# A change to a kernel

A Trainium2 kernel in raw Bass. Each change is traced through the code before it is run; then its result is given, and at the end why.

## The inputs

From the reference program:

~~~python
kernel_name = 'mk_vit_tower_d2_tok_img1024_r4_66972a'
~~~

The reference program's inputs, by name, type and shape:

~~~text
x: float32 [64, 3, 96, 96]
L0_tok_cls_token: float32 [1, 1, 256]
L0_tok_cls_pos_embedding: float32 [1, 1, 256]
L0_tok_ln1_g: float32 [768]
L0_tok_ln1_b: float32 [768]
L0_tok_W: float32 [768, 256]
L0_tok_bias: float32 [256]
L0_tok_ln2_g: float32 [256]
L0_tok_ln2_b: float32 [256]
L0_attn_wq: float32 [256, 256]
L0_attn_bq: float32 [256]
L0_attn_wk: float32 [256, 256]
L0_attn_bk: float32 [256]
L0_attn_wv: float32 [256, 256]
L0_attn_bv: float32 [256]
L0_attn_wp: float32 [256, 256]
L0_attn_bp: float32 [256]
L0_ffn_w1: float32 [1024, 256]
L0_ffn_conv_w: float32 [1024, 1, 3]
L0_ffn_conv_b: float32 [1024]
L0_ffn_w2: float32 [256, 1024]
L1_attn_Wq: float32 [256, 256]
L1_attn_bq: float32 [256]
L1_attn_Wk: float32 [256, 256]
L1_attn_bk: float32 [256]
L1_attn_Wv: float32 [256, 256]
L1_attn_bv: float32 [256]
L1_attn_Wo: float32 [256, 256]
L1_attn_bo: float32 [256]
L1_attn_rel_bias: float32 [257, 16]
L1_ffn_Wr: float32 [256, 16]
L1_ffn_br: float32 [16]
L1_ffn_W1: float32 [16, 256, 512]
L1_ffn_b1: float32 [16, 512]
L1_ffn_W2: float32 [16, 512, 256]
L1_ffn_b2: float32 [16, 256]
~~~

## The kernel

This version passes the check below. Parts that the changes do not touch are left out, as marked.

~~~python
from contextlib import ExitStack
import numpy as np
import concourse.bass as bass
from concourse import mybir
F32 = mybir.dt.float32
BF16 = mybir.dt.bfloat16
U32 = mybir.dt.uint32
I32 = mybir.dt.int32
ALU = mybir.AluOpType
ACT = mybir.ActivationFunctionType
AX = mybir.AxisListType
P = 128
B, C, IMG, PATCH = 64, 3, 96, 16
HP = IMG // PATCH
NP = HP * HP
T = NP + 1
D = 256
FP = C * PATCH * PATCH
KF = FP // P
H, DH = 16, 16
QH = 64 // DH
FH = 1024
MH = FH // P
E, EH = 16, 512
EPS = 1e-5
MAGIC = 1.5 * 2.0 ** 23
NI = 8
NB = B // NI
CTX = 2
ITERS = NB // CTX
NT = NI * T
J = 3
R = (NT + J - 1) // J
NTP = J * R
NPB = NI * NP
RP = NPB // J
NPAIR = NI // 2
HT = H * T
GH = 3
G = 6
GK = GH * T
PR = 64 + T
Y0 = 2 * PR
DV = DH + 1
COLS = NB * J
PAIRS = 2 * B * T
TILES = (PAIRS + E * (P - 1)) // P
SLOTS = TILES * P
NROWS = SLOTS + P
class Bag:
    pass
def phase(nc, fn, *args):
    with ExitStack() as c:
        used = []
        def sem(name):
            used.append(c.enter_context(nc.semaphore(name)))
            return used[-1]
        fn(nc, c, sem, *args)
        numbers = sorted(s.num for s in used)
        with nc.Block() as block:
            @block.gpsimd
            def _(g):
                start = 0
                for i in range(1, len(numbers) + 1):
                    if i == len(numbers) or numbers[i] != numbers[i - 1] + 1:
                        g.sem_clear(range(numbers[start], numbers[i - 1] + 1))
                        start = i
def group_col(g):
    return GK * g if g < G - 1 else HT - GK
def build(nc, d, out):
    h0 = nc.dram_tensor("tokens_d", (B * T + P, D), F32, kind="Internal").ap()
    base_d = nc.dram_tensor("base_d", (COLS, R, D), F32, kind="Internal").ap()
    xs_d = nc.dram_tensor("xs_d", (NROWS, D), F32, kind="Internal").ap()
    os_d = nc.dram_tensor("os_d", (NROWS, D), F32, kind="Internal").ap()
    b1_d = nc.dram_tensor("b1_d", (3, E * EH), BF16, kind="Internal").ap()
    b2_d = nc.dram_tensor("b2_d", (3, E * D), BF16, kind="Internal").ap()
    with ExitStack() as ctx:
        def sb(name, shape, dt=F32):
            return ctx.enter_context(nc.sbuf_tensor(name, shape, dt))
        k = Bag()
        k.ident = sb("ident", [P, P])
        k.ident_bf = sb("ident_bf", [P, P], BF16)
        k.ones = sb("ones", [P, P])
        k.xn = sb("xn", [R, COLS, D])
        k.logits = sb("logits", [R, COLS, E])
        k.ps = ctx.enter_context(nc.psum_tensor("ps", [P, 8, 512], F32))
        with ExitStack() as tower_ctx:
            def sbt(name, shape, dt=F32):
                return tower_ctx.enter_context(nc.sbuf_tensor(name, shape, dt))
            k.half = sbt("half", [P, J])
            k.attn = []
            for l in range(2):
                a = Bag()
                a.w = sbt(f"attn_w{l}", [P, 4, 2, D])
                a.qb, a.kb, a.vb = (sbt(f"attn_{n}b{l}", [P, 2]) for n in "qkv")
                a.ob = sbt(f"attn_ob{l}", [P, D])
                a.bias = sbt(f"score_bias{l}", [P, HT])
                k.attn.append(a)
            k.rot = sbt("rot", [P, P])
            k.cos, k.sin = sbt("cos", [P, T]), sbt("sin", [P, T])
            k.head_mask = sbt("head_mask", [P, QH])
            k.value_mask = sbt("value_mask", [GK, H])
            k.w1 = sbt("w1", [P, 2, FH], BF16)
            k.w2 = sbt("w2", [P, MH, D], BF16)
            k.wunit = sbt("wunit", [P, 2])
            k.conv = sbt("conv", [P, MH, 4])
            k.wr = sbt("wr", [P, 2, E])
            k.br = sbt("br", [P, E])
            phase(nc, setup_embed, d, k, h0, xs_d, os_d, b1_d, b2_d)
            phase(nc, tower, k, h0, base_d)
        phase(nc, experts, d, k, base_d, xs_d, os_d, b1_d, b2_d, out)
def setup_embed(nc, ctx, sem, d, k, h0, xs_d, os_d, b1_d, b2_d):
    def sb(name, shape, dt=F32):
        return ctx.enter_context(nc.sbuf_tensor(name, shape, dt))
    wp = sb("wp", [P, KF, D])
# ... lines 116 to 119 left out
    out_bias = sb("out_bias", [RP, D])
    g2, b2, pos = sb("g2", [RP, D]), sb("b2", [RP, D]), sb("pos", [RP, J, D])
    cls, cls_pos = sb("cls", [B, D]), sb("cls_pos", [B, D])
    zero = sb("zero", [P, D])
    rel_rev = sb("rel_rev", [P, H, T])
    wt = [sb("w1_raw", [P, 2 * FH]), sb("w2_raw", [P, MH * D])]
    wq = [sb("w1_round", [P, 2 * FH]), sb("w2_round", [P, MH * D])]
    wsum, wscale = sb("wsum", [P, 2]), sb("wscale", [P, 2])
    eb = [sb("eb1", [E, EH]), sb("eb2", [E, D])]
    ebr = [sb("eb1_rest", [E, EH]), sb("eb2_rest", [E, D])]
    ebp = [[sb(f"eb{n + 1}_part{i}", [E, (EH, D)[n]], BF16) for i in range(3)] for n in range(2)]
    loads = [
        (k.ident[:, :], d.ident), (wp[:, :, :], d.W.rearrange("(k p) n -> p k n", p=P)),
        (g1[:, :], d.ln1_g), (b1[:, :], d.ln1_b), (bias_row[:, :], d.tok_bias.unsqueeze(0)),
        (g2[:, :], d.ln2_g.unsqueeze(0).broadcast_to([RP, D])), (b2[:, :], d.ln2_b.unsqueeze(0).broadcast_to([RP, D])),
        (pos[:, :, :], d.pos), (cls[:, :], d.cls.unsqueeze(0).broadcast_to([B, D])),
# ... lines 136 to 149 left out
    loaded, rel_loaded, filled = sem("loaded"), sem("rel_loaded"), sem("filled")
# ... lines 151 to 156 left out
    with nc.Block() as block:
        @block.sync
        def _(sp):
            for dst, src in loads:
                sp.dma_start(dst, src).then_inc(loaded, 16)
            sp.wait_ge(rel_clear, 1)
            rel = bass.AP(d.relT.tensor, 128 - (T - 1), [[1, T], [2 * 128 + 1, H], [1, T]])
            for o in (0, 64):
                sp.dma_start(rel_rev[o:o + T, :, :], rel).then_inc(rel_loaded, 16)
            sp.wait_ge(const_set, 5)
            sp.dma_start(h0[B * T:B * T + P, :], zero[:, :]).then_inc(filled, 16)
            sp.dma_start(xs_d.rearrange("(a p) n -> p a n", p=P),
                         zero[:, :].unsqueeze(1).broadcast_to([P, NROWS // P, D])).then_inc(filled, 16)
            sp.dma_start(os_d[SLOTS:NROWS, :], zero[:, :]).then_inc(filled, 16)
            sp.wait_ge(cls_done, 1)
            sp.dma_start(h0[0:B * T, :].rearrange("(b t) n -> b t n", t=T)[:, 0, :], cls[:, :]).then_inc(filled, 16)
            for n, dst in enumerate((b1_d, b2_d)):
                for i in range(3):
                    sp.wait_ge(split, 5 * n + (1, 3, 5)[i])
                    sp.dma_start(dst[i, :].rearrange("(e n) -> e n", e=E), ebp[n][i][:, :]).then_inc(split_out, 16)
            sp.wait_ge(filled, 16 * 4)
            sp.wait_ge(split_out, 16 * 6)
        @block.gpsimd
        def _(g):
            g.memset(rel_rev[:, :, :], 0.0).then_inc(rel_clear, 1)
            g.memset(k.ones[:, :], 1.0).then_inc(const_set, 1)
            g.memset(mean_w[:, :], 1.0 / FP).then_inc(const_set, 1)
            g.memset(zero[:, :], 0.0).then_inc(const_set, 1)
            g.memset(k.half[:, :], -0.5).then_inc(const_set, 1)
            g.wait_ge(rel_loaded, 32)
            rr = rel_rev[:, :, :]
            back = bass.AP(rr.tensor, T - 1, [list(rr.ap[0]), [T, H], [-1, T]])
            g.tensor_copy(k.attn[1].bias[:, :].rearrange("p (h t) -> p h t", h=H), back).then_inc(rel_done, 1)
        @block.vector
        def _(v):
            v.wait_ge(loaded, 16 * len(loads))
            v.tensor_copy(k.ident_bf[:, :], k.ident[:, :]).then_inc(const_set, 1)
            for i in range(KF):
                v.tensor_scalar(wc[:, i, 0:D], wp[:, i, :], g1[:, i:i + 1], None, ALU.mult).then_inc(gained, 1)
            v.memset(wc[:, :, D:D + 1], 1.0).then_inc(gained, 1)
            v.tensor_add(cls[:, :], cls[:, :], cls_pos[:, :]).then_inc(cls_done, 1)
            v.tensor_tensor(pos[:, :, :], pos[:, :, :], b2[:, :].unsqueeze(1).broadcast_to([RP, J, D]), ALU.add)\
                .then_inc(pos_done, 1)
            for n in range(2):
                v.tensor_reduce(wsum[:, n:n + 1], wt[n][:, :], AX.X, ALU.add, apply_absolute_value=True)\
                    .then_inc(wsum_done, 1)
            v.wait_ge(mean_mm, 1)
            v.tensor_tensor(wc[:, :, 0:D], wc[:, :, 0:D], k.ps[:, 0, 0:D].unsqueeze(1).broadcast_to([P, KF, D]),
                            ALU.subtract).then_inc(centred, 1)
            v.wait_ge(bias_mm, 1)
            v.tensor_copy(out_bias[:, :], k.ps[0:RP, 1, 0:D]).then_inc(centred, 1)
            v.wait_ge(wsum_mm, 1)
            v.tensor_scalar(wsum[:, :], k.ps[:, 2, 0:2], 1.0 / (D * FH), 1e-5, ALU.mult, ALU.max).then_inc(wq_step, 1)
            v.wait_ge(wq_step, 1)
            v.reciprocal(wscale[:, :], wsum[:, :]).then_inc(wq_step, 1)
            v.wait_ge(wq_step, 2)
            v.reciprocal(k.wunit[:, :], wscale[:, :]).then_inc(wq_step, 1)
            for n, dst in enumerate((k.w1[:, :, :], k.w2[:, :, :])):
                v.tensor_scalar(wq[n][:, :], wt[n][:, :], wscale[:, n:n + 1], MAGIC, ALU.mult, ALU.add)\
                    .then_inc(wq_step, 1)
                v.wait_ge(wq_step, 4 + 3 * n)
                v.tensor_scalar(wq[n][:, :], wq[n][:, :], MAGIC, -1.0, ALU.subtract, ALU.max).then_inc(wq_step, 1)
                v.wait_ge(wq_step, 5 + 3 * n)
                v.tensor_scalar(dst.rearrange("p k n -> p (k n)"), wq[n][:, :], 1.0, None, ALU.min)\
                    .then_inc(wq_step, 1)
            for n in range(2):
                v.tensor_copy(ebp[n][0][:, :], eb[n][:, :]).then_inc(split, 1)
                v.wait_ge(split, 5 * n + 1)
                v.tensor_tensor(ebr[n][:, :], eb[n][:, :], ebp[n][0][:, :], ALU.subtract).then_inc(split, 1)
                v.wait_ge(split, 5 * n + 2)
                v.tensor_copy(ebp[n][1][:, :], ebr[n][:, :]).then_inc(split, 1)
                v.wait_ge(split, 5 * n + 3)
                v.tensor_tensor(ebr[n][:, :], ebr[n][:, :], ebp[n][1][:, :], ALU.subtract).then_inc(split, 1)
                v.wait_ge(split, 5 * n + 4)
                v.tensor_copy(ebp[n][2][:, :], ebr[n][:, :]).then_inc(split, 1)
        @block.scalar
        def _(a):
            a.wait_ge(loaded, 16 * len(loads))
            for l in range(2):
                a.mul(k.attn[l].qb[:, :], k.attn[l].qb[:, :], DH ** -0.5).then_inc(q_scaled, 1)
        @block.tensor
        def _(t):
            t.wait_ge(const_set, 5)
            t.wait_ge(loaded, 16 * len(loads))
            t.wait_ge(gained, KF)
            for i in range(KF):
                mm = t.matmul(k.ps[:, 0, 0:D], mean_w[:, :], wc[:, i, 0:D], start=(i == 0), stop=(i == KF - 1))
            mm.then_inc(mean_mm, 1)
            for i in range(KF):
                t.matmul(k.ps[0:RP, 1, 0:D], b1[:, i:i + 1].broadcast_to([P, RP]), wp[:, i, :],
                         start=(i == 0), stop=False)
            t.matmul(k.ps[0:RP, 1, 0:D], k.ones[0:1, 0:RP], bias_row[:, :], start=False, stop=True)\
                .then_inc(bias_mm, 1)
            t.wait_ge(wsum_done, 2)
            t.matmul(k.ps[:, 2, 0:2], k.ones[:, :], wsum[:, :], start=True, stop=True).then_inc(wsum_mm, 1)
    cs = []
# ... lines 253 to 262 left out
        c.norm, c.powers, c.stored = sem(f"e_norm{s}"), sem(f"e_powers{s}"), sem(f"stored{s}")
        c.z_done, c.tok_done = sem(f"z_done{s}"), sem(f"tok_done{s}")
        cs.append(c)
    ps = k.ps
    NORM = 9
    PIECES = 10
# ... lines 269 to 276 left out
        def _(sp):
            def load(c, it):
                sp.dma_start(c.x[:, :, :], d.x[:, bass.ds(it * (CTX * NPB) + c.s * NPB, NPB)]
                             .rearrange("(k p) n -> p k n", p=P)).then_inc(c.x_loaded, 16)
            for c in cs:
                load(c, 0)
            def body(it, last):
                for c in cs:
                    if not last:
                        sp.wait_ge(c.prod_mm, it + 1)
                        load(c, it + 1)
                for c in cs:
                    sp.wait_ge(c.tok_done, it + 1)
                    for j in range(J):
                        for row, n, img, s in pieces(j):
                            sp.dma_start(h0[bass.ds(it * (CTX * NI * T) + ((c.s * NI + img) * T + 1 + s), n), :],
                                         c.tok[row:row + n, j, :]).then_inc(c.stored, 16)
            with sp.Fori(0, ITERS - 1) as it:
                body(it, False)
            body(ITERS - 1, True)
            for c in cs:
                sp.wait_ge(c.stored, 16 * PIECES * ITERS)
        @block.scalar
        def _(a):
            with a.Fori(0, ITERS) as it:
                for c in cs:
                    a.wait_ge(c.x_loaded, it * 16 + 16)
                    for i in range(KF):
                        a.activation(c.xx[:, i, :], c.x[:, i, :], ACT.Square).then_inc(c.squared, 1)
        @block.tensor
        def _(t):
            def body(it, first):
                for c in cs:
                    t.wait_ge(c.x_loaded, it * 16 + 16)
                    if not first:
                        t.wait_ge(c.z_done, it)
                    for j in range(J):
                        for i in range(KF):
                            t.matmul(ps[0:RP, 4 * c.s + j, 0:D + 1], c.x[:, i, RP * j:RP * j + RP], wc[:, i, :],
                                     start=(i == 0), stop=(i == KF - 1))
                    t.wait_ge(c.squared, it * KF + KF)
                    for j in range(J):
                        for i in range(KF):
                            mm = t.matmul(ps[0:RP, 4 * c.s + 3, j:j + 1], c.xx[:, i, RP * j:RP * j + RP],
                                          k.ones[:, 0:1], start=(i == 0), stop=(i == KF - 1))
                    mm.then_inc(c.prod_mm, 1)
            body(0, True)
            with t.Fori(1, ITERS) as it:
                body(it, False)
        @block.gpsimd
        def _(g):
            def body(it, first):
                for c in cs:
                    g.wait_ge(c.norm, it * NORM + 4)
                    g.tensor_tensor(c.rstd[:, :], c.var[:, :], k.half[0:RP, :], ALU.pow).then_inc(c.powers, 1)
                for c in cs:
                    g.wait_ge(c.norm, it * NORM + 7)
                    g.tensor_tensor(c.rstd[:, :], c.var[:, :], k.half[0:RP, :], ALU.pow).then_inc(c.powers, 1)
                for c in cs:
                    g.wait_ge(c.norm, it * NORM + 9)
                    if not first:
                        g.wait_ge(c.stored, it * (16 * PIECES))
                    g.tensor_tensor(c.tok[:, :, :], c.z[:, :, :], pos[:, :, :], ALU.add).then_inc(c.tok_done, 1)
            body(0, True)
            with g.Fori(1, ITERS) as it:
                body(it, False)
# ... lines 343 to 390 left out
def tower(nc, ctx, sem, k, h0, base_d):
    def sb(name, shape, dt=F32):
        return ctx.enter_context(nc.sbuf_tensor("t_" + name, shape, dt))
    SIGNALS = dict(
# ... lines 395 to 407 left out
    cs = []
    for s in range(CTX):
        c = Bag()
        c.s, c.sem = s, {n: sem(f"{n}_{s}") for n in SIGNALS}
        c.ps = k.ps[:, 4 * s:4 * s + 4, :]
        c.h, c.hb, c.xh, c.qf = (sb(f"{n}{s}", [R, J, D]) for n in ("h", "hb", "xh", "qf"))
# ... lines 414 to 417 left out
        c.xt = sb(f"xt{s}", [P, 2, NTP])
# ... lines 419 to 452 left out
    def wait(eng, c, it, name, n):
        eng.wait_ge(c.sem[name], it * SIGNALS[name] + n)
# ... lines 455 to 457 left out
    LENGTH = dict(project0=30.0, attend0=38.0, ffn=50.0, project1=26.0, attend1=40.0)
    STAGES = tuple(LENGTH)
# ... lines 460 to 476 left out
        first, last = STAGES[0], STAGES[-1]
        together(stages(cs[0], [(n, 0) for n in STAGES]),
                 stages(cs[1], [(n, 0) for n in STAGES[:-1]], LENGTH[first]))
# ... lines 480 to 483 left out
    PAIR_SPAN = NPAIR + 2.5
    def sync_program(sp):
        def load(c, it):
            row = it * (CTX * NT) + c.s * NT
            sp.dma_start(c.h_in[:, :, :], h0[bass.ds(row, NTP), :].rearrange("(j p) n -> p j n", p=R))\
                .then_inc(c.sem["h_loaded"], 16)
# ... lines 490 to 494 left out
        def body(it, first, last):
            for c in cs:
                if c is b and not first:
                    store(b, it - 1)
                if not last:
                    wait(sp, c, it, "h_bias", 1)
                    load(c, it + 1)
            store(a, it)
# ... lines 503 to 724 left out
    def gpsimd_program(g):
        def power(c, it, n):
            wait(g, c, it, "ln", 4 * n + 3)
            g.tensor_tensor(c.rstd[:, :], c.var[:, :], k.half[0:R, :], ALU.pow).then_inc(c.sem["ln_power"], 1)
# ... lines 729 to 744 left out
        def stage(name, c, it):
# ... lines 746 to 761 left out
            if l == 1:
                yield (NPAIR + 1.8) / PAIR_SPAN
                power(c, it, 3)
                yield 1.0
                wait(g, c, it, "ln", 16)
                g.tensor_copy(k.xn[:, bass.ds(it * (CTX * J) + c.s * J, J), :], c.xh[:, :, :])\
                    .then_inc(c.sem["xn_kept"], 1)
                wait(g, c, it, "logit", 1)
                wait(g, c, it, "xn_kept", 1)
                g.tensor_tensor(c.base[:, :, :], c.h[:, :, :], c.xh[:, :, :], ALU.add).then_inc(c.sem["base"], 1)
        run(g, stage)
    def scalar_program(a):
        def evacuate_x(c, it, n):
            wait(a, c, it, "xt_mm", max(n, 1))
            a.activation(c.xt[:, :, :], c.ps[:, 0:2, 0:NTP], ACT.Copy).then_inc(c.sem["xt"], 1)
        def queries_keys(c, it, l):
            w = k.attn[l]
# ... lines 779 to 854 left out
    def tensor_program(t):
# ... lines 856 to 1009 left out
        def stage(name, c, it):
# ... lines 1011 to 1038 left out
            if l == 1:
                yield (NPAIR + 2.1) / PAIR_SPAN
                transpose_x(c, it, 3)
                yield (NPAIR + 2.3) / PAIR_SPAN
                wait(t, c, it, "xt", 3)
                for j in range(J):
                    for f in range(2):
# ... lines 1046 to 1052 left out
        block.gpsimd(gpsimd_program)
        block.scalar(scalar_program)
        block.tensor(tensor_program)
def experts(nc, ctx, sem, d, k, base_d, xs_d, os_d, b1_d, b2_d, out):
    def sb(name, shape, dt=F32):
        return ctx.enter_context(nc.sbuf_tensor(name, shape, dt))
    ew1 = sb("ew1", [P, E, 2, EH])
    ew2 = sb("ew2", [P, E, EH // P, D])
    eb1, eb2 = sb("eb1_rows", [3, E, EH], BF16), sb("eb2_rows", [3, E, D], BF16)
    ones_bf = sb("ones_bf", [P, P], BF16)
    w1, w2 = sb("weight1", [R, COLS]), sb("weight2", [R, COLS])
    dest = [sb("dest1", [R, COLS], U32), sb("dest2", [R, COLS], U32)]
    tile_expert = sb("tile_expert", [1, TILES], I32)
    ew_loaded, eb_loaded = sem("ew_loaded"), sem("eb_loaded")
    scattered = [sem("scattered1"), sem("scattered2")]
    ps = k.ps
    with ExitStack() as dctx:
        def sbd(name, shape, dt=F32):
            return dctx.enter_context(nc.sbuf_tensor(name, shape, dt))
        big = [R, COLS, E]
        pr, pr2, ta, tb = (sbd(n, big) for n in ("probs", "probs_rest", "tmp_a", "tmp_b"))
        oh = [sbd("choice1", big), sbd("choice2", big)]
        both = sbd("both", big, BF16)
# ... lines 1076 to 1078 left out
        rank, upto, valid, spare, tile_no = (sbd("rank", [R, E]), sbd("upto", [R, R]), sbd("valid", [R, COLS]),
                                             sbd("spare", [R, 2, COLS]), sbd("tile_no", [1, TILES]))
        upto_bf = sbd("upto_bf", [R, R], BF16)
        t_loaded, step, expo, counted, dests = sem("t_loaded"), sem("step"), sem("expo"), sem("counted"), sem("dests")
        experts_known = sem("experts_known")
        tables = [(rank[:, :], d.rank), (upto[:, :], d.upto), (valid[:, :], d.valid), (spare[:, :, :], d.spare),
                  (tile_no[:, :], d.tile_no)]
        with nc.Block() as block:
            @block.sync
            def _(sp):
                for dst, src in tables:
                    sp.dma_start(dst, src).then_inc(t_loaded, 16)
                for n, (dst, src) in enumerate(((eb1, b1_d), (eb2, b2_d))):
                    sp.dma_start(dst[:, :, :].rearrange("i e n -> i (e n)"), src).then_inc(eb_loaded, 16)
                for e in range(E):
                    sp.dma_start(ew1[:, e, :, :], d.W1[e].rearrange("(k p) n -> p k n", p=P)).then_inc(ew_loaded, 16)
                for e in range(E):
                    sp.dma_start(ew2[:, e, :, :], d.W2[e].rearrange("(k p) n -> p k n", p=P)).then_inc(ew_loaded, 16)
            @block.scalar
            def _(a):
                a.wait_ge(step, 2)
                a.activation(pr[:, :, :], pr[:, :, :], ACT.Exp).then_inc(expo, 1)
            @block.tensor
            def _(t):
                t.wait_ge(t_loaded, 16 * len(tables))
                t.wait_ge(counted, 1)
                flat = both[:, :, :].rearrange("p c e -> p (c e)")
                t.matmul(ps[0:R, 0, 0:COLS * E], upto_bf[:, :], flat, start=True, stop=True).then_inc(counted, 1)
                t.matmul(ps[0:R, 1, 0:COLS * E], ones_bf[0:R, 0:R], flat, start=True, stop=True).then_inc(counted, 1)
            @block.vector
            def _(v):
# ... lines 1110 to 1179 left out
                for n in range(2):
                    did(v.tensor_tensor(dst[:, :, :], src[:, :, :], oh[n][:, :, :], ALU.mult))
                    did(v.tensor_reduce(red[:, :], dst[:, :, :], AX.X, ALU.add))
                    v.tensor_tensor(dest[n][:, :], red[:, :], spare[:, n, :], ALU.add).then_inc(dests, 1)
                    v.wait_ge(dests, n + 1)
            @block.gpsimd
            def _(g):
                for n in range(2):
                    g.wait_ge(dests, n + 1)
                    for i in range(COLS):
                        g.indirect_dma_start(xs_d, bass.IndirectOffsetOnAxis(ap=dest[n][:, i:i + 1], axis=0),
                                             k.xn[:, i, :], None).then_inc(scattered[n], 16)
                for n in range(2):
                    g.wait_ge(scattered[n], 16 * COLS)
    cs = []
    for s in range(2):
        c = Bag()
        c.s = s
        c.x, c.xt = sb(f"mx{s}", [P, D]), sb(f"mxt{s}", [P, 2, P])
        c.h, c.ht, c.o = sb(f"mh{s}", [P, EH]), sb(f"mht{s}", [P, EH]), sb(f"mo{s}", [P, D])
        c.x_in, c.x_turned, c.xt_ready = sem(f"x_in{s}"), sem(f"x_turned{s}"), sem(f"xt_ready{s}")
        c.h_mm, c.gelu, c.h_turned, c.ht_ready = sem(f"h_mm{s}"), sem(f"gelu{s}"), sem(f"h_turned{s}"), sem(f"ht_ready{s}")
        c.o_mm, c.o_ready, c.o_out = sem(f"o_mm{s}"), sem(f"o_ready{s}"), sem(f"o_out{s}")
        c.ps = ps[:, 4 * s:4 * s + 4, :]
        cs.append(c)
    N = TILES // 2
    with nc.Block() as block:
        @block.sync
        def _(sp):
            def load(c, it):
                sp.dma_start(c.x[:, :], xs_d[bass.ds(it * (2 * P) + c.s * P, P), :]).then_inc(c.x_in, 16)
            for c in cs:
                load(c, 0)
            def body(it, last):
                for c in cs:
                    if not last:
                        sp.wait_ge(c.x_turned, it + 1)
                        load(c, it + 1)
                for c in cs:
                    sp.wait_ge(c.o_ready, it + 1)
                    sp.dma_start(os_d[bass.ds(it * (2 * P) + c.s * P, P), :], c.o[:, :]).then_inc(c.o_out, 16)
            with sp.Fori(0, N - 1) as it:
                body(it, False)
            body(N - 1, True)
            for c in cs:
                sp.wait_ge(c.o_out, 16 * N)
        @block.tensor
        def _(t):
            t.wait_ge(ew_loaded, 16 * 2 * E)
            t.wait_ge(eb_loaded, 32)
            def body(it, first):
                experts_of = []
                for c in cs:
                    t.wait_ge(c.x_in, it * 16 + 16)
                    for f in range(2):
                        tr = t.transpose(c.ps[:, 0, P * f:P * f + P], c.x[:, P * f:P * f + P], k.ident[:, :])
                    tr.then_inc(c.x_turned, 1)
                for c in cs:
                    e = t.value_load(tile_expert[0:1, bass.ds(it * 2 + c.s, 1)], min_val=0, max_val=E - 1)
                    experts_of.append(e)
                    t.matmul(c.ps[:, 1, :], ones_bf[0:3, :], eb1[:, bass.ds(e, 1), :].rearrange("i o n -> i (o n)"),
                             start=True, stop=False)
                    t.wait_ge(c.xt_ready, it + 1)
                    for f in range(2):
                        mm = t.matmul(c.ps[:, 1, :], c.xt[:, f, :],
                                      ew1[:, bass.ds(e, 1), f, :].rearrange("p o n -> p (o n)"),
                                      start=False, stop=(f == 1))
                    mm.then_inc(c.h_mm, 1)
                for c in cs:
                    t.wait_ge(c.gelu, it + 1)
                    for f in range(4):
                        tr = t.transpose(c.ps[:, 2, P * f:P * f + P], c.h[:, P * f:P * f + P], k.ident[:, :])
                    tr.then_inc(c.h_turned, 1)
                for c, e in zip(cs, experts_of):
                    if not first:
                        t.wait_ge(c.o_ready, it)
                    t.matmul(c.ps[:, 3, 0:D], ones_bf[0:3, :], eb2[:, bass.ds(e, 1), :].rearrange("i o n -> i (o n)"),
                             start=True, stop=False)
                    t.wait_ge(c.ht_ready, it + 1)
                    for f in range(4):
                        mm = t.matmul(c.ps[:, 3, 0:D], c.ht[:, P * f:P * f + P],
                                      ew2[:, bass.ds(e, 1), f, :].rearrange("p o n -> p (o n)"),
                                      start=False, stop=(f == 3))
                    mm.then_inc(c.o_mm, 1)
            body(0, True)
            with t.Fori(1, N) as it:
                body(it, False)
        @block.scalar
        def _(a):
            with a.Fori(0, N) as it:
                for c in cs:
                    a.wait_ge(c.h_mm, it + 1)
                    a.activation(c.h[:, :], c.ps[:, 1, :], ACT.Gelu).then_inc(c.gelu, 1)
        @block.vector
        def _(v):
            def body(it, first):
                for c in cs:
                    v.wait_ge(c.x_turned, it + 1)
                    v.tensor_copy(c.xt[:, :, :].rearrange("p f n -> p (f n)"), c.ps[:, 0, 0:2 * P]).then_inc(c.xt_ready, 1)
                for c in cs:
                    v.wait_ge(c.h_turned, it + 1)
                    v.tensor_copy(c.ht[:, :], c.ps[:, 2, :]).then_inc(c.ht_ready, 1)
                for c in cs:
                    v.wait_ge(c.o_mm, it + 1)
                    if not first:
                        v.wait_ge(c.o_out, it * 16)
                    v.tensor_copy(c.o[:, :], c.ps[:, 3, 0:D]).then_inc(c.o_ready, 1)
            body(0, True)
            with v.Fori(1, N) as it:
                body(it, False)
    NBUF = 6
    ob = [[ew1[0:R, i, n, 0:D] for i in range(NBUF)] for n in range(2)]
    res = [ew1[0:R, i, 0, D:2 * D] for i in range(NBUF)]
    got = [sem(f"got{i}") for i in range(NBUF)]
    based = [sem(f"based{i}") for i in range(NBUF)]
    first_add, summed = sem("first_add"), sem("summed")
    stored = [sem(f"final{i}") for i in range(NBUF)]
    out_rows = out.rearrange("b t n -> (b t) n")
    with nc.Block() as block:
        @block.gpsimd
        def _(g):
            for i in range(COLS):
                b = i % NBUF
                if i >= NBUF:
                    g.wait_ge(summed, i - NBUF + 1)
                for n in range(2):
                    g.indirect_dma_start(ob[n][b], None, os_d,
                                         bass.IndirectOffsetOnAxis(ap=dest[n][:, i:i + 1], axis=0)).then_inc(got[b], 16)
        @block.sync
        def _(sp):
            for i in range(COLS):
                b = i % NBUF
                if i >= NBUF:
                    sp.wait_ge(stored[b], 16 * (i // NBUF))
                sp.dma_start(res[b], base_d[i]).then_inc(based[b], 16)
        @block.vector
        def _(v):
            for i in range(COLS):
                b = i % NBUF
                v.wait_ge(based[b], 16 * (i // NBUF + 1))
                v.wait_ge(got[b], 32 * (i // NBUF + 1))
                v.scalar_tensor_tensor(res[b], ob[0][b], w1[:, i:i + 1], res[b], ALU.mult, ALU.add)\
                    .then_inc(first_add, 1)
                v.wait_ge(first_add, i + 1)
                v.scalar_tensor_tensor(res[b], ob[1][b], w2[:, i:i + 1], res[b], ALU.mult, ALU.add)\
                    .then_inc(summed, 1)
        @block.scalar
        def _(a):
            for i in range(COLS):
                b = i % NBUF
                rows = R if i % J < J - 1 else NT - (J - 1) * R
                start = NT * (i // J) + R * (i % J)
                a.wait_ge(summed, i + 1)
                a.dma_start(out_rows[start:start + rows, :], res[b][0:rows, :]).then_inc(stored[b], 16)
            for b in range(NBUF):
                a.wait_ge(stored[b], 16 * len(range(b, COLS, NBUF)))
def shape_constants():
    f = np.float32
    t = {}
# ... lines 1339 to 1371 left out
    for n in range(2):
        spare[:, n, :] = (1.0 - valid) * (SLOTS + n * COLS + np.arange(COLS))
    t["spare"] = spare
    t["tile_no"] = np.arange(TILES, dtype=f)[None]
    return t
def kernel(**inputs):
    import concourse.bacc as bacc
    from concourse.bass_utils import run_bass_kernel_spmd
    a = {n: np.asarray(v) for n, v in inputs.items()}
    nc = bacc.Bacc("TRN2", target_bir_lowering=False, num_devices=1)
    arrays = {}
    def give(name, array):
        array = np.ascontiguousarray(array)
        name = "in_" + name
        arrays[name] = array
        return nc.dram_tensor(name, array.shape, mybir.dt.from_np(array.dtype), kind="ExternalInput").ap()
    def columns(v, n):
        return v.reshape(n, P).T
    d, t = Bag(), shape_constants()
    d.ident, d.pos, d.cos, d.sin, d.rot = (give(n, t[n]) for n in ("ident", "pos", "cos", "sin", "rot"))
    d.head_mask, d.value_mask, d.causal = (give(n, t[n]) for n in ("head_mask", "value_mask", "causal"))
    d.rank, d.upto, d.valid, d.spare, d.tile_no = (give(n, t[n]) for n in ("rank", "upto", "valid", "spare", "tile_no"))
    x = a["x"].reshape(B, C, HP, PATCH, HP, PATCH)
    d.x = give("x", x.transpose(3, 5, 1, 0, 2, 4).reshape(FP, B * NP))
    d.cls, d.cls_pos = give("cls", a["L0_tok_cls_token"].reshape(D)), give("cls_pos", a["L0_tok_cls_pos_embedding"].reshape(D))
    d.ln1_g, d.ln1_b = give("ln1_g", columns(a["L0_tok_ln1_g"], KF)), give("ln1_b", columns(a["L0_tok_ln1_b"], KF))
    d.W, d.tok_bias = give("W", a["L0_tok_W"]), give("tok_bias", a["L0_tok_bias"])
    d.ln2_g, d.ln2_b = give("ln2_g", a["L0_tok_ln2_g"]), give("ln2_b", a["L0_tok_ln2_b"])
    d.attn_w = [[give(f"L0_{n}", a[f"L0_attn_{n}"].T) for n in ("wq", "wk", "wv", "wp")],
                [give(f"L1_{n}", a[f"L1_attn_{n}"]) for n in ("Wq", "Wk", "Wv", "Wo")]]
    d.attn_b = [[give(f"L{l}_b{n}", columns(a[f"L{l}_attn_b{n}"], 2)) for n in "qkv"] for l in range(2)]
    d.attn_ob = [give("L0_bp", a["L0_attn_bp"]), give("L1_bo", a["L1_attn_bo"])]
    d.w1T, d.w2T = give("w1T", a["L0_ffn_w1"].T), give("w2T", a["L0_ffn_w2"].T)
    conv = np.concatenate((a["L0_ffn_conv_w"].reshape(FH, 3), a["L0_ffn_conv_b"].reshape(FH, 1)), axis=1)
    d.conv = give("conv", conv.reshape(MH, P, 4).transpose(1, 0, 2))
    d.relT = give("relT", a["L1_attn_rel_bias"].T)
    d.Wr, d.br = give("Wr", a["L1_ffn_Wr"]), give("br", a["L1_ffn_br"])
    d.W1, d.b1, d.W2, d.b2 = (give(n, a[f"L1_ffn_{n}"]) for n in ("W1", "b1", "W2", "b2"))
    out = nc.dram_tensor("out", (B, T, D), F32, kind="ExternalOutput").ap()
    build(nc, d, out)
    r = run_bass_kernel_spmd(nc, [arrays], core_ids=[0])
    return r.results[0]["out"]
~~~

## The check

Each version is built for the chip and then run in the instruction-level simulator with its race detector on. The run must end, and the outputs must be finite and agree with the reference within bounds. A version can fail by a data race, a semaphore race, a deadlock, NaN or inf, wrong values, a read of memory that it has not written, or a refusal by the build. The simulator fills memory that was never written with NaN and refuses most reads of bytes that still belong to an earlier tile. The race detector takes semaphore waits and drains, with what follows from them, as order. Queue order serves between TensorE's matmuls and transposes, except in the row-tile case below; on another engine it does not order a compute instruction's write after an earlier compute instruction's read, whatever the distance. It also counts as data races, when nothing orders them, two engines on one PSUM bank and 32-partition quadrant, reads included; two matmuls from different row tiles of one tiling mode into one bank and quadrant; and two Pool instructions in which different Q7 cores both read or both write the same 16 partitions, the cores being counted from each operand's start partition. A wait on an engine's compute instruction covers its earlier compute instructions. Most reads of SBUF or PSUM bytes last written under another tensor's name are refused, padding included.

## Change 1, to the kernel above

~~~diff
--- before.py
+++ after.py
@@ -47,6 +47,7 @@
 TILES = (PAIRS + E * (P - 1)) // P
 SLOTS = TILES * P
 NROWS = SLOTS + P
+XW = D + 2
 class Bag:
     pass
 def phase(nc, fn, *args):
@@ -70,8 +71,8 @@
 def build(nc, d, out):
     h0 = nc.dram_tensor("tokens_d", (B * T + P, D), F32, kind="Internal").ap()
     base_d = nc.dram_tensor("base_d", (COLS, R, D), F32, kind="Internal").ap()
-    xs_d = nc.dram_tensor("xs_d", (NROWS, D), F32, kind="Internal").ap()
-    os_d = nc.dram_tensor("os_d", (NROWS, D), F32, kind="Internal").ap()
+    xs_d = nc.dram_tensor("xs_d", (NROWS, XW), F32, kind="Internal").ap()
+    weighted_d = nc.dram_tensor("weighted_d", (2 * COLS * R + P, D), F32, kind="Internal").ap()
     b1_d = nc.dram_tensor("b1_d", (3, E * EH), BF16, kind="Internal").ap()
     b2_d = nc.dram_tensor("b2_d", (3, E * D), BF16, kind="Internal").ap()
     with ExitStack() as ctx:
@@ -81,7 +82,7 @@
         k.ident = sb("ident", [P, P])
         k.ident_bf = sb("ident_bf", [P, P], BF16)
         k.ones = sb("ones", [P, P])
-        k.xn = sb("xn", [R, COLS, D])
+        k.xn = sb("xn", [R, COLS, XW])
         k.logits = sb("logits", [R, COLS, E])
         k.ps = ctx.enter_context(nc.psum_tensor("ps", [P, 8, 512], F32))
         with ExitStack() as tower_ctx:
@@ -106,10 +107,10 @@
             k.conv = sbt("conv", [P, MH, 4])
             k.wr = sbt("wr", [P, 2, E])
             k.br = sbt("br", [P, E])
-            phase(nc, setup_embed, d, k, h0, xs_d, os_d, b1_d, b2_d)
+            phase(nc, setup_embed, d, k, h0, xs_d, weighted_d, b1_d, b2_d)
             phase(nc, tower, k, h0, base_d)
-        phase(nc, experts, d, k, base_d, xs_d, os_d, b1_d, b2_d, out)
-def setup_embed(nc, ctx, sem, d, k, h0, xs_d, os_d, b1_d, b2_d):
+        phase(nc, experts, d, k, base_d, xs_d, weighted_d, b1_d, b2_d, out)
+def setup_embed(nc, ctx, sem, d, k, h0, xs_d, weighted_d, b1_d, b2_d):
     def sb(name, shape, dt=F32):
         return ctx.enter_context(nc.sbuf_tensor(name, shape, dt))
     wp = sb("wp", [P, KF, D])
@@ -120,7 +121,7 @@
     out_bias = sb("out_bias", [RP, D])
     g2, b2, pos = sb("g2", [RP, D]), sb("b2", [RP, D]), sb("pos", [RP, J, D])
     cls, cls_pos = sb("cls", [B, D]), sb("cls_pos", [B, D])
-    zero = sb("zero", [P, D])
+    zero, filler = sb("zero", [P, D]), sb("filler", [P, XW])
     rel_rev = sb("rel_rev", [P, H, T])
     wt = [sb("w1_raw", [P, 2 * FH]), sb("w2_raw", [P, MH * D])]
     wq = [sb("w1_round", [P, 2 * FH]), sb("w2_round", [P, MH * D])]
@@ -129,7 +130,7 @@
     ebr = [sb("eb1_rest", [E, EH]), sb("eb2_rest", [E, D])]
     ebp = [[sb(f"eb{n + 1}_part{i}", [E, (EH, D)[n]], BF16) for i in range(3)] for n in range(2)]
     loads = [
-        (k.ident[:, :], d.ident), (wp[:, :, :], d.W.rearrange("(k p) n -> p k n", p=P)),
+        (k.ident[:, :], d.ident), (filler[:, :], d.filler), (wp[:, :, :], d.W.rearrange("(k p) n -> p k n", p=P)),
         (g1[:, :], d.ln1_g), (b1[:, :], d.ln1_b), (bias_row[:, :], d.tok_bias.unsqueeze(0)),
         (g2[:, :], d.ln2_g.unsqueeze(0).broadcast_to([RP, D])), (b2[:, :], d.ln2_b.unsqueeze(0).broadcast_to([RP, D])),
         (pos[:, :, :], d.pos), (cls[:, :], d.cls.unsqueeze(0).broadcast_to([B, D])),
@@ -163,11 +164,13 @@
             rel = bass.AP(d.relT.tensor, 128 - (T - 1), [[1, T], [2 * 128 + 1, H], [1, T]])
             for o in (0, 64):
                 sp.dma_start(rel_rev[o:o + T, :, :], rel).then_inc(rel_loaded, 16)
+            sp.wait_ge(loaded, 16 * len(loads))
             sp.wait_ge(const_set, 5)
             sp.dma_start(h0[B * T:B * T + P, :], zero[:, :]).then_inc(filled, 16)
             sp.dma_start(xs_d.rearrange("(a p) n -> p a n", p=P),
-                         zero[:, :].unsqueeze(1).broadcast_to([P, NROWS // P, D])).then_inc(filled, 16)
-            sp.dma_start(os_d[SLOTS:NROWS, :], zero[:, :]).then_inc(filled, 16)
+                         filler[:, :].unsqueeze(1).broadcast_to([P, NROWS // P, XW])).then_inc(filled, 16)
+            sp.dma_start(weighted_d[0:2 * COLS * R, :].rearrange("(a b) n -> a b n", b=J * R)[:, J * R - 1, :],
+                         zero[0:2 * NB, :]).then_inc(filled, 16)
             sp.wait_ge(cls_done, 1)
             sp.dma_start(h0[0:B * T, :].rearrange("(b t) n -> b t n", t=T)[:, 0, :], cls[:, :]).then_inc(filled, 16)
             for n, dst in enumerate((b1_d, b2_d)):
@@ -764,7 +767,7 @@
                 power(c, it, 3)
                 yield 1.0
                 wait(g, c, it, "ln", 16)
-                g.tensor_copy(k.xn[:, bass.ds(it * (CTX * J) + c.s * J, J), :], c.xh[:, :, :])\
+                g.tensor_copy(k.xn[:, bass.ds(it * (CTX * J) + c.s * J, J), 0:D], c.xh[:, :, :])\
                     .then_inc(c.sem["xn_kept"], 1)
                 wait(g, c, it, "logit", 1)
                 wait(g, c, it, "xn_kept", 1)
@@ -1053,22 +1056,23 @@
         block.gpsimd(gpsimd_program)
         block.scalar(scalar_program)
         block.tensor(tensor_program)
-def experts(nc, ctx, sem, d, k, base_d, xs_d, os_d, b1_d, b2_d, out):
+def experts(nc, ctx, sem, d, k, base_d, xs_d, weighted_d, b1_d, b2_d, out):
     def sb(name, shape, dt=F32):
         return ctx.enter_context(nc.sbuf_tensor(name, shape, dt))
     ew1 = sb("ew1", [P, E, 2, EH])
     ew2 = sb("ew2", [P, E, EH // P, D])
     eb1, eb2 = sb("eb1_rows", [3, E, EH], BF16), sb("eb2_rows", [3, E, D], BF16)
     ones_bf = sb("ones_bf", [P, P], BF16)
-    w1, w2 = sb("weight1", [R, COLS]), sb("weight2", [R, COLS])
-    dest = [sb("dest1", [R, COLS], U32), sb("dest2", [R, COLS], U32)]
     tile_expert = sb("tile_expert", [1, TILES], I32)
     ew_loaded, eb_loaded = sem("ew_loaded"), sem("eb_loaded")
-    scattered = [sem("scattered1"), sem("scattered2")]
     ps = k.ps
     with ExitStack() as dctx:
         def sbd(name, shape, dt=F32):
             return dctx.enter_context(nc.sbuf_tensor(name, shape, dt))
+        w1, w2 = sbd("weight1", [R, COLS]), sbd("weight2", [R, COLS])
+        dest = [sbd("dest1", [R, COLS], U32), sbd("dest2", [R, COLS], U32)]
+        row_ids = sbd("row_ids", [R, 2, COLS])
+        scattered, tagged = [sem("scattered1"), sem("scattered2")], sem("rows_tagged")
         big = [R, COLS, E]
         pr, pr2, ta, tb = (sbd(n, big) for n in ("probs", "probs_rest", "tmp_a", "tmp_b"))
         oh = [sbd("choice1", big), sbd("choice2", big)]
@@ -1082,7 +1086,7 @@
         t_loaded, step, expo, counted, dests = sem("t_loaded"), sem("step"), sem("expo"), sem("counted"), sem("dests")
         experts_known = sem("experts_known")
         tables = [(rank[:, :], d.rank), (upto[:, :], d.upto), (valid[:, :], d.valid), (spare[:, :, :], d.spare),
-                  (tile_no[:, :], d.tile_no)]
+                  (tile_no[:, :], d.tile_no), (row_ids[:, :, :], d.row_ids)]
         with nc.Block() as block:
             @block.sync
             def _(sp):
@@ -1184,24 +1188,31 @@
                     v.wait_ge(dests, n + 1)
             @block.gpsimd
             def _(g):
-                for n in range(2):
+                g.wait_ge(t_loaded, 16 * len(tables))
+                for n, w in enumerate((w1, w2)):
                     g.wait_ge(dests, n + 1)
+                    if n == 1:
+                        g.wait_ge(scattered[0], 16 * COLS)
+                    g.tensor_copy(k.xn[:, :, D:D + 1], row_ids[:, n, :].unsqueeze(2)).then_inc(tagged, 1)
+                    g.tensor_copy(k.xn[:, :, D + 1:XW], w[:, :].unsqueeze(2)).then_inc(tagged, 1)
+                    g.wait_ge(tagged, 2 * n + 2)
                     for i in range(COLS):
                         g.indirect_dma_start(xs_d, bass.IndirectOffsetOnAxis(ap=dest[n][:, i:i + 1], axis=0),
                                              k.xn[:, i, :], None).then_inc(scattered[n], 16)
-                for n in range(2):
-                    g.wait_ge(scattered[n], 16 * COLS)
+                g.wait_ge(scattered[1], 16 * COLS)
     cs = []
     for s in range(2):
         c = Bag()
         c.s = s
-        c.x, c.xt = sb(f"mx{s}", [P, D]), sb(f"mxt{s}", [P, 2, P])
+        c.x, c.xt = sb(f"mx{s}", [P, XW]), sb(f"mxt{s}", [P, 2, P])
         c.h, c.ht, c.o = sb(f"mh{s}", [P, EH]), sb(f"mht{s}", [P, EH]), sb(f"mo{s}", [P, D])
+        c.to, c.weight = sb(f"result_row{s}", [P, 1], U32), sb(f"pair_weight{s}", [P, 1])
         c.x_in, c.x_turned, c.xt_ready = sem(f"x_in{s}"), sem(f"x_turned{s}"), sem(f"xt_ready{s}")
         c.h_mm, c.gelu, c.h_turned, c.ht_ready = sem(f"h_mm{s}"), sem(f"gelu{s}"), sem(f"h_turned{s}"), sem(f"ht_ready{s}")
-        c.o_mm, c.o_ready, c.o_out = sem(f"o_mm{s}"), sem(f"o_ready{s}"), sem(f"o_out{s}")
+        c.o_mm, c.o_ready, c.o_out, c.tags = sem(f"o_mm{s}"), sem(f"o_ready{s}"), sem(f"o_out{s}"), sem(f"tags{s}")
         c.ps = ps[:, 4 * s:4 * s + 4, :]
         cs.append(c)
+    base_in = sem("base_in")
     N = TILES // 2
     with nc.Block() as block:
         @block.sync
@@ -1210,30 +1221,47 @@
                 sp.dma_start(c.x[:, :], xs_d[bass.ds(it * (2 * P) + c.s * P, P), :]).then_inc(c.x_in, 16)
             for c in cs:
                 load(c, 0)
-            def body(it, last):
-                for c in cs:
-                    if not last:
-                        sp.wait_ge(c.x_turned, it + 1)
-                        load(c, it + 1)
-                for c in cs:
-                    sp.wait_ge(c.o_ready, it + 1)
-                    sp.dma_start(os_d[bass.ds(it * (2 * P) + c.s * P, P), :], c.o[:, :]).then_inc(c.o_out, 16)
-            with sp.Fori(0, N - 1) as it:
+            sp.dma_start(k.xn[:, :, 0:D], base_d.rearrange("c r n -> r c n")).then_inc(base_in, 16)
+            with sp.Fori(1, N) as it:
+                for c in cs:
+                    sp.wait_ge(c.x_turned, it)
+                    sp.nop(nofuse=True)
+                    sp.wait_ge(c.tags, it * 2)
+                    sp.nop(nofuse=True)
+                    load(c, it)
+            sp.wait_ge(base_in, 16)
+        @block.gpsimd
+        def _(g):
+            def body(it, first):
+                for c in cs:
+                    g.wait_ge(c.x_in, it * 16 + 16)
+                    if not first:
+                        g.wait_ge(c.o_out, it * 16)
+                    g.nop(nofuse=True)
+                    g.tensor_copy(c.to[:, :], c.x[:, D:D + 1]).then_inc(c.tags, 1)
+                    g.tensor_copy(c.weight[:, :], c.x[:, D + 1:XW]).then_inc(c.tags, 1)
+                for c in cs:
+                    g.wait_ge(c.tags, it * 2 + 2)
+                    g.wait_ge(c.o_ready, it + 1)
+                    g.nop(nofuse=True)
+                    g.indirect_dma_start(weighted_d, bass.IndirectOffsetOnAxis(ap=c.to[:, 0:1], axis=0),
+                                         c.o[:, :], None).then_inc(c.o_out, 16)
+            body(0, True)
+            with g.Fori(1, N) as it:
                 body(it, False)
-            body(N - 1, True)
             for c in cs:
-                sp.wait_ge(c.o_out, 16 * N)
+                g.wait_ge(c.o_out, 16 * N)
         @block.tensor
         def _(t):
             t.wait_ge(ew_loaded, 16 * 2 * E)
             t.wait_ge(eb_loaded, 32)
-            def body(it, first):
+            def turn_x(c, it):
+                t.wait_ge(c.x_in, it * 16 + 16)
+                for f in range(2):
+                    tr = t.transpose(c.ps[:, 0, P * f:P * f + P], c.x[:, P * f:P * f + P], k.ident[:, :])
+                tr.then_inc(c.x_turned, 1)
+            def body(it, first, last):
                 experts_of = []
-                for c in cs:
-                    t.wait_ge(c.x_in, it * 16 + 16)
-                    for f in range(2):
-                        tr = t.transpose(c.ps[:, 0, P * f:P * f + P], c.x[:, P * f:P * f + P], k.ident[:, :])
-                    tr.then_inc(c.x_turned, 1)
                 for c in cs:
                     e = t.value_load(tile_expert[0:1, bass.ds(it * 2 + c.s, 1)], min_val=0, max_val=E - 1)
                     experts_of.append(e)
@@ -1246,6 +1274,8 @@
                                       start=False, stop=(f == 1))
                     mm.then_inc(c.h_mm, 1)
                 for c in cs:
+                    if not last:
+                        turn_x(c, it + 1)
                     t.wait_ge(c.gelu, it + 1)
                     for f in range(4):
                         tr = t.transpose(c.ps[:, 2, P * f:P * f + P], c.h[:, P * f:P * f + P], k.ident[:, :])
@@ -1261,9 +1291,12 @@
                                       ew2[:, bass.ds(e, 1), f, :].rearrange("p o n -> p (o n)"),
                                       start=False, stop=(f == 3))
                     mm.then_inc(c.o_mm, 1)
-            body(0, True)
-            with t.Fori(1, N) as it:
-                body(it, False)
+            for c in cs:
+                turn_x(c, 0)
+            body(0, True, False)
+            with t.Fori(1, N - 1) as it:
+                body(it, False, False)
+            body(N - 1, False, True)
         @block.scalar
         def _(a):
             with a.Fori(0, N) as it:
@@ -1272,67 +1305,69 @@
                     a.activation(c.h[:, :], c.ps[:, 1, :], ACT.Gelu).then_inc(c.gelu, 1)
         @block.vector
         def _(v):
-            def body(it, first):
-                for c in cs:
-                    v.wait_ge(c.x_turned, it + 1)
-                    v.tensor_copy(c.xt[:, :, :].rearrange("p f n -> p (f n)"), c.ps[:, 0, 0:2 * P]).then_inc(c.xt_ready, 1)
-                for c in cs:
+            def turned_x(c, it, first):
+                v.wait_ge(c.x_turned, it + 1)
+                if not first:
+                    v.wait_ge(c.h_mm, it)
+                v.tensor_copy(c.xt[:, :, :].rearrange("p f n -> p (f n)"), c.ps[:, 0, 0:2 * P]).then_inc(c.xt_ready, 1)
+            def body(it, first, last):
+                for c in cs:
+                    if not last:
+                        turned_x(c, it + 1, False)
                     v.wait_ge(c.h_turned, it + 1)
                     v.tensor_copy(c.ht[:, :], c.ps[:, 2, :]).then_inc(c.ht_ready, 1)
                 for c in cs:
-                    v.wait_ge(c.o_mm, it + 1)
+                    v.wait_ge(c.tags, it * 2 + 2)
                     if not first:
                         v.wait_ge(c.o_out, it * 16)
-                    v.tensor_copy(c.o[:, :], c.ps[:, 3, 0:D]).then_inc(c.o_ready, 1)
-            body(0, True)
-            with v.Fori(1, N) as it:
-                body(it, False)
-    NBUF = 6
-    ob = [[ew1[0:R, i, n, 0:D] for i in range(NBUF)] for n in range(2)]
-    res = [ew1[0:R, i, 0, D:2 * D] for i in range(NBUF)]
-    got = [sem(f"got{i}") for i in range(NBUF)]
-    based = [sem(f"based{i}") for i in range(NBUF)]
-    first_add, summed = sem("first_add"), sem("summed")
-    stored = [sem(f"final{i}") for i in range(NBUF)]
+                    v.wait_ge(c.o_mm, it + 1)
+                    v.tensor_scalar(c.o[:, :], c.ps[:, 3, 0:D], c.weight[:, :], None, ALU.mult).then_inc(c.o_ready, 1)
+            for c in cs:
+                turned_x(c, 0, True)
+            body(0, True, False)
+            with v.Fori(1, N - 1) as it:
+                body(it, False, False)
+            body(N - 1, False, True)
+    taken = ew1[0:R, :, :, :].rearrange("p e f n -> p (e f n)")
+    got = [[taken[:, (2 * b + n) * J * D:(2 * b + n + 1) * J * D] for n in range(2)] for b in range(NB)]
+    got_in = [sem(f"got_in{b}") for b in range(NB)]
+    added, stored = sem("added"), sem("out_stored")
     out_rows = out.rearrange("b t n -> (b t) n")
+    last_rows = NT - (J - 1) * R
     with nc.Block() as block:
+        def load(eng, b, n):
+            rows = (n * COLS + J * b) * R
+            eng.dma_start(got[b][n].rearrange("p (j n) -> p j n", j=J),
+                          weighted_d[rows:rows + J * R, :].rearrange("(j p) n -> p j n", p=R)).then_inc(got_in[b], 16)
         @block.gpsimd
         def _(g):
-            for i in range(COLS):
-                b = i % NBUF
-                if i >= NBUF:
-                    g.wait_ge(summed, i - NBUF + 1)
-                for n in range(2):
-                    g.indirect_dma_start(ob[n][b], None, os_d,
-                                         bass.IndirectOffsetOnAxis(ap=dest[n][:, i:i + 1], axis=0)).then_inc(got[b], 16)
+            for b in range(NB):
+                load(g, b, 1)
         @block.sync
         def _(sp):
-            for i in range(COLS):
-                b = i % NBUF
-                if i >= NBUF:
-                    sp.wait_ge(stored[b], 16 * (i // NBUF))
-                sp.dma_start(res[b], base_d[i]).then_inc(based[b], 16)
+            for b in range(NB):
+                load(sp, b, 0)
+            sp.wait_ge(stored, 16 * 2 * NB)
         @block.vector
         def _(v):
-            for i in range(COLS):
-                b = i % NBUF
-                v.wait_ge(based[b], 16 * (i // NBUF + 1))
-                v.wait_ge(got[b], 32 * (i // NBUF + 1))
-                v.scalar_tensor_tensor(res[b], ob[0][b], w1[:, i:i + 1], res[b], ALU.mult, ALU.add)\
-                    .then_inc(first_add, 1)
-                v.wait_ge(first_add, i + 1)
-                v.scalar_tensor_tensor(res[b], ob[1][b], w2[:, i:i + 1], res[b], ALU.mult, ALU.add)\
-                    .then_inc(summed, 1)
+            for b in range(NB):
+                sums = k.xn[:, J * b:J * b + J, 0:D]
+                v.wait_ge(got_in[b], 32)
+                for n in range(2):
+                    v.tensor_tensor(sums, got[b][n].rearrange("p (j n) -> p j n", j=J), sums, ALU.add)\
+                        .then_inc(added, 1)
+                    if n == 0:
+                        v.wait_ge(added, 2 * b + 1)
         @block.scalar
         def _(a):
-            for i in range(COLS):
-                b = i % NBUF
-                rows = R if i % J < J - 1 else NT - (J - 1) * R
-                start = NT * (i // J) + R * (i % J)
-                a.wait_ge(summed, i + 1)
-                a.dma_start(out_rows[start:start + rows, :], res[b][0:rows, :]).then_inc(stored[b], 16)
-            for b in range(NBUF):
-                a.wait_ge(stored[b], 16 * len(range(b, COLS, NBUF)))
+            for b in range(NB):
+                a.wait_ge(added, 2 * b + 2)
+                start = NT * b
+                a.dma_start(out_rows[start:start + (J - 1) * R, :].rearrange("(j p) n -> p j n", p=R),
+                            k.xn[:, J * b:J * b + J - 1, 0:D]).then_inc(stored, 16)
+                start += (J - 1) * R
+                a.dma_start(out_rows[start:start + last_rows, :], k.xn[0:last_rows, J * b + J - 1, 0:D])\
+                    .then_inc(stored, 16)
 def shape_constants():
     f = np.float32
     t = {}
@@ -1372,6 +1407,10 @@
     for n in range(2):
         spare[:, n, :] = (1.0 - valid) * (SLOTS + n * COLS + np.arange(COLS))
     t["spare"] = spare
+    t["row_ids"] = ((np.arange(2)[None, :, None] * COLS + np.arange(COLS)[None, None]) * R
+                    + np.arange(R)[:, None, None]).astype(f)
+    t["filler"] = np.concatenate((np.zeros((P, D)), 2 * COLS * R + np.arange(P)[:, None], np.zeros((P, 1))),
+                                 axis=1).astype(f)
     t["tile_no"] = np.arange(TILES, dtype=f)[None]
     return t
 def kernel(**inputs):
@@ -1391,6 +1430,7 @@
     d.ident, d.pos, d.cos, d.sin, d.rot = (give(n, t[n]) for n in ("ident", "pos", "cos", "sin", "rot"))
     d.head_mask, d.value_mask, d.causal = (give(n, t[n]) for n in ("head_mask", "value_mask", "causal"))
     d.rank, d.upto, d.valid, d.spare, d.tile_no = (give(n, t[n]) for n in ("rank", "upto", "valid", "spare", "tile_no"))
+    d.row_ids, d.filler = give("row_ids", t["row_ids"]), give("filler", t["filler"])
     x = a["x"].reshape(B, C, HP, PATCH, HP, PATCH)
     d.x = give("x", x.transpose(3, 5, 1, 0, 2, 4).reshape(FP, B * NP))
     d.cls, d.cls_pos = give("cls", a["L0_tok_cls_token"].reshape(D)), give("cls_pos", a["L0_tok_cls_pos_embedding"].reshape(D))
~~~

### Trace

1. The hunks, in order.
 - Constants and DRAM: `XW = D + 2`; `xs_d` becomes (NROWS, XW); `os_d` is replaced by `weighted_d` (2·COLS·R+P, D); `k.xn` widens to XW.
 - Setup: a `filler` load; `sp` waits on `loaded`; `xs_d` is filled from `filler`; one row of each block of `weighted_d` is zeroed.
 - Tower: the `k.xn` copy goes to columns 0:D.
 - Expert routing: `w1`, `w2` and `dest` move to `dctx`; `row_ids` and `tagged` are new; Pool tags rows before scattering.
 - Expert loop: `c.to`, `c.weight`, `c.tags` and `base_in` are new; Pool scatters results; `turn_x` runs one tile ahead; Vector multiplies by the weight.
 - Final block: plain loads into `taken`, sums in `k.xn`, stores on one semaphore.
 - Host: `row_ids` and `filler` tables.

2. Constants. T=37, NT=296, R=99, COLS=24, NB=8. PAIRS=4736, TILES=6768//128=52, SLOTS=6656, NROWS=6784 (53 groups of 128), N=26. `weighted_d` has 4752+128=4880 rows.

3. Setup. `filled` receives h0, `xs_d`, `weighted_d` and cls: 4 DMAs, matching `16 * 4`. `filler` is loaded before use through `sp.wait_ge(loaded, 16 * len(loads))`. The zeroing view has 4752/297=16 blocks, matching `zero[0:2 * NB, :]`, and picks row 296 of each. That is partition 98 of j=2, the one invalid token row. Are all other rows below 4752 written? Each valid pair carries id (n·24+col)·99+p, and the scatter writes that row. Invalid tokens go to `xs_d` rows from SLOTS up, which no tile loads, so their result rows stay zero. All read rows are covered.

4. Tagging. `row_ids` is loaded and waited for through `t_loaded`. Are `w1` and `w2` complete? Their writers are left out, but the `dests` loop ends Vector's program, and a wait on its increments covers earlier Vector instructions. For n=0 the two copies bring `tagged` to 2, then 24 scatters follow. For n=1, `g.wait_ge(scattered[0], 16 * COLS)` waits for 384, the full sum, before columns 256 and 257 are rewritten. `scattered[1]` is drained before the block ends. Both copies start at partition 0, so each Q7 core keeps its own partitions. `dest` and the weights have no reader after `dctx` closes.

5. Space in the expert phase. ew1 and ew2 take 64 KiB each, the bias rows 24 KiB, `k.xn` 24.2 KiB, the two contexts about 14 KiB, and logits and constants about 3 KiB: about 193 KiB against about 208. The setup growth is 1032 bytes for `filler` and 192 for `k.xn`; its total cannot be formed from the printed lines.

6. Loads of `c.x`. Tile 0 needs nothing. At it=1 `sp` needs x_turned≥1 and tags≥2, so both the transposes and the two Pool reads of tile 0 are over. At it=25 it needs 25 and 50. One load is outstanding per `x_in`, so 16·(it+1) identifies it.

7. Pool state. Can `c.to` be rewritten under the scatter reading it? Trip 1 waits o_out≥16 first. Can `c.weight` be rewritten before Vector has used it? Pool waited o_ready≥1 in trip 0, which follows the multiply. Vector waits tags≥2·it+2 before reading the weight and o_out≥16·it before overwriting `c.o`. The ids reach 4879, exact in fp32, and are converted to U32. `tensor_scalar` takes one PSUM tensor and a [P,1] SBUF scalar and writes SBUF, which is legal.

8. Pipelined Tensor and Vector. Bank 0: `turn_x(c, it+1)` comes after this trip's `xt_ready` wait for tile it, so Vector's read is over. `c.xt` is rewritten only after h_mm≥it+1. Bank 1 is rewritten after `gelu`, bank 2 after `ht_ready`, bank 3 after `o_ready`. `c.h` and `c.ht` are rewritten after later Tensor increments that cover their readers. The contexts use banks 0–3 and 4–7.

9. Is there a cycle? In Tensor trip 0, tile 1's transposes need its load, which needs tile 0's transposes and tags; neither needs trip 0's result. In middle trip 10, tile 11's load needs tags≥22, which needs o_out≥160, the scatter of trip 9, whose o matmuls preceded trip 10. Vector's tile-11 copy needs x_turned≥12 and h_mm≥11, both issued before it is required. Trip 24 turns tile 25; trip 25 has `last` set. The chain closes forward.

10. Scatter overlap. Within a tile, ids are distinct: real rows are unique and padding uses 4752+p. Across the contexts, Pool issues c0's and then c1's scatter without waiting for c0's `o_out`. If both tiles hold padding at one p, both write row 4752+p. Tiles after the last used one are all padding, so this can occur. The Trainium skill's page "DMA: Bandwidth & Descriptors" states that two DMAs through one queue are not ordered. The overlap is therefore real on paper. Those rows are never read, so no value depends on it. The next trip waits both `o_out` semaphores first.

11. Would it be reported? The printed passing code issues up to 48 unordered scatters into `xs_d` from the same queue, so a report on whole-tensor destinations is excluded. Their actual rows are distinct, though, so that code does not show how equal run-time rows are treated. This stays open.

12. Final block. `taken` holds 16·2·512=16384 floats and the pieces end at 16·768=12288. Expert matmuls ended at the block boundary. Each `got_in[b]` is named by two loads, one of Pool's and one of sync's, and Vector waits 32. `base_in` is waited on by `sp`, and the scatters from `k.xn` had finished before that load. The two adds are separated by `added`≥2b+1; the store waits 2b+2. Stores number 16, total 256, matching `16 * 2 * NB`. Last rows 98, and 198+98=296.

13. Weighing. Addresses, reuse and the pipelined order close. The riskiest access is the pair of scatters into the shared padding rows, which no line orders; it cannot change the output, and only a detector resolving run-time rows would object. The forecast leans to a pass, with a data race as the clear alternative.

Verdict before the run: it passes the check (chance of passing: 62 in 100).

### Result

The version failed with a data race.

~~~text
RaceCondition: Single-core race (core 0)
WRITE(weighted_d) without proper synchronization with prior op WRITE(weighted_d) that updates o_out0 to 208, but this WRITE only waited on o_out0 >= 192 since its last clear or decrement (4 increments before that are not counted). Both are SDMA packets (numbered per (queue, engine) ring, over the whole run, in the order their producers registered them): prior is packet #72 on SWDGE queue 0 (qPoolDynamic) engine 12; current is packet #73 on SWDGE queue 0 (qPoolDynamic) engine 12: same ring (engine 12), but no packet from #72 up to (not including) #73 carries DMB or WB, and a bit on the later pa [cut]
Prior Instruction I-5876 :  PL DMACopy out=[dt.float32@weighted_d_set:[[256, 4880], [1, 256]]] in=[dt.float32@mo0_set:[[256, 128], [1, 256]], dt.uint32@result_row0_set:[[1, 128], [1, 1]], R[Pool_last_index_5874]] queue=qPoolDynamic mode=Copy oob_is_err=True cce_op=AluOpType.bypass single_packet=False ant_dge_precooked=False  update:S[o_out0]+=16
Current Instruction I-5882 :  PL DMACopy out=[dt.float32@weighted_d_set:[[256, 4880], [1, 256]]] in=[dt.float32@mo1_set:[[256, 128], [1, 256]], dt.uint32@result_row1_set:[[1, 128], [1, 1]], R[Pool_last_index_5880]] queue=qPoolDynamic mode=Copy oob_is_err=True cce_op=AluOpType.bypass single_packet=False ant_dge_precooked=False  update:S[o_out1]+=16
~~~

## Why change 1 failed

Another version passed the same check. Against the failing version (the hunks that bear on the fault; 2 others are left out):

~~~diff
--- before.py
+++ after.py
@@ -72,7 +72,7 @@
     h0 = nc.dram_tensor("tokens_d", (B * T + P, D), F32, kind="Internal").ap()
     base_d = nc.dram_tensor("base_d", (COLS, R, D), F32, kind="Internal").ap()
     xs_d = nc.dram_tensor("xs_d", (NROWS, XW), F32, kind="Internal").ap()
-    weighted_d = nc.dram_tensor("weighted_d", (2 * COLS * R + P, D), F32, kind="Internal").ap()
+    weighted_d = nc.dram_tensor("weighted_d", (2 * COLS * R + 2 * P, D), F32, kind="Internal").ap()
     b1_d = nc.dram_tensor("b1_d", (3, E * EH), BF16, kind="Internal").ap()
     b2_d = nc.dram_tensor("b2_d", (3, E * D), BF16, kind="Internal").ap()
     with ExitStack() as ctx:
@@ -121,7 +121,7 @@
     out_bias = sb("out_bias", [RP, D])
     g2, b2, pos = sb("g2", [RP, D]), sb("b2", [RP, D]), sb("pos", [RP, J, D])
     cls, cls_pos = sb("cls", [B, D]), sb("cls_pos", [B, D])
-    zero, filler = sb("zero", [P, D]), sb("filler", [P, XW])
+    zero, filler = sb("zero", [P, D]), sb("filler", [P, 2, XW])
     rel_rev = sb("rel_rev", [P, H, T])
     wt = [sb("w1_raw", [P, 2 * FH]), sb("w2_raw", [P, MH * D])]
     wq = [sb("w1_round", [P, 2 * FH]), sb("w2_round", [P, MH * D])]
@@ -130,7 +130,7 @@
     ebr = [sb("eb1_rest", [E, EH]), sb("eb2_rest", [E, D])]
     ebp = [[sb(f"eb{n + 1}_part{i}", [E, (EH, D)[n]], BF16) for i in range(3)] for n in range(2)]
     loads = [
-        (k.ident[:, :], d.ident), (filler[:, :], d.filler), (wp[:, :, :], d.W.rearrange("(k p) n -> p k n", p=P)),
+        (k.ident[:, :], d.ident), (filler[:, :, :], d.filler), (wp[:, :, :], d.W.rearrange("(k p) n -> p k n", p=P)),
         (g1[:, :], d.ln1_g), (b1[:, :], d.ln1_b), (bias_row[:, :], d.tok_bias.unsqueeze(0)),
         (g2[:, :], d.ln2_g.unsqueeze(0).broadcast_to([RP, D])), (b2[:, :], d.ln2_b.unsqueeze(0).broadcast_to([RP, D])),
         (pos[:, :, :], d.pos), (cls[:, :], d.cls.unsqueeze(0).broadcast_to([B, D])),
@@ -167,8 +167,10 @@
             sp.wait_ge(loaded, 16 * len(loads))
             sp.wait_ge(const_set, 5)
             sp.dma_start(h0[B * T:B * T + P, :], zero[:, :]).then_inc(filled, 16)
-            sp.dma_start(xs_d.rearrange("(a p) n -> p a n", p=P),
-                         filler[:, :].unsqueeze(1).broadcast_to([P, NROWS // P, XW])).then_inc(filled, 16)
+            for s in range(2):
+                sp.dma_start(xs_d[0:SLOTS, :].rearrange("(a s p) n -> p s a n", s=2, p=P)[:, s, :, :],
+                             filler[:, s:s + 1, :].broadcast_to([P, TILES // 2, XW])).then_inc(filled, 16)
+            sp.dma_start(xs_d[SLOTS:NROWS, :], filler[:, 0, :]).then_inc(filled, 16)
             sp.dma_start(weighted_d[0:2 * COLS * R, :].rearrange("(a b) n -> a b n", b=J * R)[:, J * R - 1, :],
                          zero[0:2 * NB, :]).then_inc(filled, 16)
             sp.wait_ge(cls_done, 1)
@@ -177,7 +179,7 @@
                 for i in range(3):
                     sp.wait_ge(split, 5 * n + (1, 3, 5)[i])
                     sp.dma_start(dst[i, :].rearrange("(e n) -> e n", e=E), ebp[n][i][:, :]).then_inc(split_out, 16)
-            sp.wait_ge(filled, 16 * 4)
+            sp.wait_ge(filled, 16 * 6)
             sp.wait_ge(split_out, 16 * 6)
         @block.gpsimd
         def _(g):
@@ -1409,8 +1409,8 @@
     t["spare"] = spare
     t["row_ids"] = ((np.arange(2)[None, :, None] * COLS + np.arange(COLS)[None, None]) * R
                     + np.arange(R)[:, None, None]).astype(f)
-    t["filler"] = np.concatenate((np.zeros((P, D)), 2 * COLS * R + np.arange(P)[:, None], np.zeros((P, 1))),
-                                 axis=1).astype(f)
+    t["filler"] = np.zeros((P, 2, XW), f)
+    t["filler"][:, :, D] = 2 * COLS * R + np.arange(2)[None] * P + np.arange(P)[:, None]
     t["tile_no"] = np.arange(TILES, dtype=f)[None]
     return t
 def kernel(**inputs):
~~~

The message pairs two `weighted_d` scatters. `S[o_out0]` reaches 208 = 16·13, so the prior one is context 0's in trip `it` = 12. The current one is context 1's, likely of the same trip, which has waited only for 192 = 16·12.

The change fills every `xs_d` row p with the one id `2 * COLS * R + np.arange(P)[:, None]`, so padding at position p of any tile goes to row 4752+p. Pool's second loop waits on each context's own `c.tags` and `c.o_ready`, never on the other's `o_out`. The page "DMA: Bandwidth & Descriptors" does not order two DMAs, even on one ring; the message says the same of engine 12. Tiles 24 and 25 are likely the first pair padded at a common p.

The repair's `2 * COLS * R + 2 * P` rows and `np.arange(2)[None] * P`, laid out by tile parity through `xs_d[0:SLOTS, :]`, send even tiles to 4752+p and odd ones to 4880+p. Trips of one context are separated by `g.wait_ge(c.o_out, it * 16)`. This cures the overlap.

Only the checker objects. The final loads stop at row 4752, so whichever padding write lands is never read (from the code; not run on a chip).

The trace in hindsight. Steps 11 and 13 went wrong. Step 10 had already found the exact pair. Step 11 then left open "how equal run-time rows are treated", although its own inference answered it. The passing kernel's 48 unordered scatters into `xs_d` show that declared whole-tensor destinations do not count. By the message, what counts is the rows actually written, and the check lists a data race as a failure of its own, beside wrong values, with no exception for bytes that nothing reads later. Step 13 let "it cannot change the output" weigh towards a pass, though that is no defence against a race detector.

Step 10's example is also narrower than the event. It looks to all-padding tiles at the end. At least 4736/128 = 37 tiles are used, so tiles 24 and 25 lie in the used range and likely end two experts' rows. `TILES` reserves up to P − 1 padding rows per expert, so partly padded neighbours were to be expected. The other sums hold on recount.

To carry over. When a change sends padding rows of an indirect scatter to shared dump rows, compare the actual indices of every two scatters in flight together; two unordered writes to one row are a race to this checker even if nothing reads the row.
